# A change to a kernel

A Trainium2 kernel in raw Bass. Each change is traced through the code before it is run; then its result is given, and at the end why.

## The inputs

From the reference program:

~~~python
kernel_name = 'mk_flamingo_gated_d2_seqx_r4_67ae4e'
~~~

The reference program's inputs, by name, type and shape:

~~~text
x: float32 [16, 128, 256]
ctx_1024: float32 [16, 128, 256]
mask_BxS_ik0: int32 [16, 128]
g_xattn: float32 [2]
g_ffn: float32 [2]
L0_xattn_Wq: float32 [256, 256]
L0_xattn_bq: float32 [256]
L0_xattn_Wk: float32 [256, 256]
L0_xattn_bk: float32 [256]
L0_xattn_Wv: float32 [256, 256]
L0_xattn_bv: float32 [256]
L0_xattn_Wo: float32 [256, 256]
L0_xattn_bo: float32 [256]
L0_ffn_Wg: float32 [16, 256]
L0_ffn_W1: float32 [16, 256, 256]
L0_ffn_W2: float32 [16, 128, 256]
L0_ffn_Ws1: float32 [256, 512]
L0_ffn_Ws2: float32 [256, 256]
L1_xattn_Wq: float32 [256, 256]
L1_xattn_bq: float32 [256]
L1_xattn_Wk: float32 [256, 256]
L1_xattn_bk: float32 [256]
L1_xattn_Wv: float32 [256, 256]
L1_xattn_bv: float32 [256]
L1_xattn_Wo: float32 [256, 256]
L1_xattn_bo: float32 [256]
L1_ffn_router_w: float32 [256, 8]
L1_ffn_router_b: float32 [8]
L1_ffn_W1: float32 [8, 256, 1024]
L1_ffn_b1: float32 [8, 1024]
L1_ffn_W2: float32 [8, 1024, 256]
L1_ffn_b2: float32 [8, 256]
~~~

## The kernel

This version passes the check below. Parts that the changes do not touch are left out, as marked.

~~~python
from contextlib import ExitStack
import concourse.bass as bass
from concourse import mybir
F32 = mybir.dt.float32
BF16 = mybir.dt.bfloat16
I32 = mybir.dt.int32
U16 = mybir.dt.uint16
ALU = mybir.AluOpType
ACT = mybir.ActivationFunctionType
AX = mybir.AxisListType
P = 128
T = 16
D = 256
KT = D // P
# ... lines 15 to 20 left out
STAIR = 96 + P
WORK = 11472
# ... lines 23 to 34 left out
TAG = 4
SLAB = (KT * 2 * F0 + D, F1 + (F1 // P // 2) * D)
class Tile:
    def __init__(self, r, off, unroll=2):
        self.r, self.off, self.unroll = r, off, unroll
    def plus(self, k):
        return Tile(self.r, self.off + k, self.unroll)
    @property
    def v(self):
        return self.unroll * self.r + self.off
    @property
    def par(self):
        return self.off % 2
    @property
    def half(self):
        return self.unroll // 2 * self.r + self.off // 2
    @property
    def quarter(self):
        assert self.unroll == 4
        return self.r + self.off // 4
def at(ap, i):
    return ap[:, bass.ds(i, 1), :].rearrange("p a d -> p (a d)")
def need(eng, sem, v):
    if isinstance(v, int) and v <= 0:
        return
    eng.wait_ge(sem, v)
def known(eng, t, offsets):
    if not isinstance(t.v, int):
        for k in offsets:
            eng.lower_val(t.v + k)
def column(ap, first, r, last, width):
    return ap[:, first:first + last + width][:, bass.ds(r, width)]
class Experts:
# ... lines 68 to 71 left out
    def bounded(self, value, scale):
        return self.nc.s_assert_within(value, 0, self.most * scale,
                                       skip_runtime_bounds_check_because="the table holds expert numbers, clamped when it is made")
    def fetch(self, table, j):
        self.eng.reg_load(self.loaded, table[0:1, bass.ds(j.v, 4)])
# ... lines 77 to 80 left out
    def last(self, scale, back=1):
        return self.bounded(self.eng.snap(self.kept[back - 1]), scale)
class Gate:
    def __init__(self, eng, passed):
        self.eng, self.passed, self.count, self.trips = eng, passed, 0, 1
    def __call__(self, *waits):
        for sem, v in waits:
            need(self.eng, sem, v)
        if not all(isinstance(v, int) for _, v in waits):
            self.eng.sem_inc(self.passed, 1)
            self.count += self.trips
    def close(self):
        if self.count:
# ... lines 94 to 100 stand in the diff
        return [(step, half, step) for half in range(2)]
    if step < 8:
        return [(step + step // 7, half, T + step) for half in range(2)]
    return [ALONE[step]] if step in ALONE else []
def inside(t, k):
# ... lines 106 to 117 stand in the diff
def tiles(eng, n, first, last, step, gate=None, unroll=2):
    trips = (n - first - last) // unroll
    assert first + unroll * trips + last == n
    for i in range(first):
        step(Tile(0, i, unroll))
    if gate:
        gate.trips = trips
    if trips:
        with eng.Fori(0, trips) as r:
            for i in range(unroll):
                step(Tile(r, first + i, unroll))
    if gate:
        gate.trips = 1
    for i in range(n - last, n):
        step(Tile(0, i, unroll))
def build(nc, A, out):
    with ExitStack() as ctx:
        def sb(name, shape, dt=F32):
            return ctx.enter_context(nc.sbuf_tensor(name, shape, dt))
        def sem(name):
            return ctx.enter_context(nc.semaphore(name))
        def sem2(name):
            return [sem(f"{name}{i}") for i in range(2)]
# ... lines 141 to 165 left out
        blank = sb("blank", [P, 2 * D + 2 * TAG], BF16)
# ... lines 167 to 183 left out
        work = sb("work", [P, WORK])
        used = [0]
        def part(cols):
            v = work[:, used[0]:used[0] + cols]
            used[0] += cols
# ... lines 189 to 191 left out
        stage = part(SLAB[1])
        shared_cols = used[0]
        kbd = [part(KT * 2 * P).rearrange("p (m a t) -> p m a t", m=KT, a=2) for _ in range(2)]
        probT = [part(GH * P) for _ in range(4)]
        qT = [part(KT * P) for _ in range(2)]
        vpad = [part(H // 2 * VB) for _ in range(2)]
        ctxT = [part(KT * P) for _ in range(2)]
        oT = part(KT * P)
# ... lines 200 to 210 stand in the diff
        used[0] = shared_cols
        rtmp = [part(48 * 16) for _ in range(4)]
        rsmall = part(16 * T)
        used[0] = shared_cols - SLAB[1]
# ... lines 215 to 218 left out
        assert used[0] <= shared_cols
        used[0] = 0
        rows_tagged = [part(2 * (D + TAG)) for _ in range(2)]
# ... lines 222 to 224 left out
        row_tags = [v.rearrange("p (i d) -> p i d", i=2)[:, :, D:D + TAG] for v in rows_tagged]
# ... lines 226 to 232 left out
        assert F0 * 2 == D
# ... lines 234 to 238 left out
        assert used[0] <= WORK
        n = T * SLAB[0]
        both1 = arena[:].rearrange("p (s h f) -> p s h f", s=T, h=2)
        whi = [arena[:, 0:n].rearrange("p (s f) -> p s f", s=T), both1[:, :, 0, :]]
        wlo = [arena[:, n:2 * n].rearrange("p (s f) -> p s f", s=T), both1[:, :, 1, :]]
        o = 2 * T * SLAB[0]
        xT = arena[:, o:o + T * 4 * P].rearrange("p (t c) -> p t c", t=T)
        o += T * 4 * P
        NS = KT * 2 * FS + KT * D
        shi, slo = arena[:, o:o + NS], arena[:, o + NS:o + 2 * NS]
        o += 2 * NS
        sstage = arena[:, o:o + 2 * NS].bitcast(F32)
        o += 2 * NS
        logit = arena[:, o:o + 2 * T * 16].bitcast(F32)
        assert o <= 10 * 2 * SLAB[1]
        o = 6 * 2 * SLAB[1]
        qmask = arena[:, o:o + 2 * T * P].bitcast(I32)
        bias32 = arena[:, o + 2 * T * P:o + 2 * T * P + 8 * D].bitcast(F32)
        o = 7 * 2 * SLAB[1] + SLAB[1]
# ... lines 258 to 270 left out
        xg = [nc.dram_tensor(f"xg{L}", [EXPERTS[L] * REGION + SPARE[L] * P, w], dt, kind="Internal").ap()
              for L, (w, dt) in enumerate(((2 * D, BF16), (D + TAG, I32)))]
        y = nc.dram_tensor("y0", [SLOT_TILES[0] * P, D], F32, kind="Internal").ap()
        const_in = sem("const_in")
        cf_in, cb_in, stairs_in, gate_in, mask_in = sem("cf_in"), sem("cb_in"), sem("stairs_in"), sem("gate_in"), sem("mask_in")
        wat_in = {n: sem("wat_in_" + n) for n in "qkvo"}
        bv_in = sem("bv_in")
        ctx_in, x_in = sem2("ctx_in"), sem2("x_in")
        stage_in = sem2("stage_in")
        sw_in = sem("sw_in")
        zero_set, zero_out = sem("zero_set"), sem("zero_out")
        set_ok, half_set = sem("set_ok"), sem("half_set")
        ones_ok = sem("ones_ok")
        st_ok, mv_ok, ve_ok, rstd_ok, xn_ok, pe_T, xnT_ok = (
            sem2(s) for s in ("st_ok", "mv_ok", "ve_ok", "rstd_ok", "xn_ok", "pe_T", "xnT_ok"))
        pe_k, pe_v, pe_q = sem("pe_k"), sem("pe_v"), sem("pe_q")
        k_ok, v_ok, q_ok = sem("k_ok"), sem("v_ok"), sem("q_ok")
        bias_ok, row_ok, qrow_ok = sem("bias_ok"), sem("row_ok"), sem("qrow_ok")
        pe_s, mx_ok, mh_ok, ml_ok, pe_mt, mt_ok = (sem(s) for s in ("pe_s", "mx_ok", "mh_ok", "ml_ok", "pe_mt", "mt_ok"))
# ... lines 290 to 296 stand in the diff
        picked, both_ok, pe_rank, rank_read, pair_ok = (
            sem(s) for s in ("picked", "both_ok", "pe_rank", "rank_read", "pair_ok"))
        expo_ok, m_ok, slot_ok, tail_ok = (sem(s) for s in ("expo_ok", "m_ok", "slot_ok", "tail_ok"))
        tail_out = sem2("tail_out")
        xthi_ok, xt_ok, index_ok = sem("xthi_ok"), sem("xt_ok"), sem("index_ok")
        scattered = sem2("scattered")
        sh_up, sh_sig, sh_h, sh_hi, sh_lo, sh_dn, sh_x = (
            sem("sh_" + s) for s in ("up", "sig", "h", "hi", "lo", "dn", "x"))
        sws_ok = sem("sws_ok")
        ex = [{s: sem(f"ex{L}_{s}") for s in
               ("rows0", "rows1", "pe_rT", "rT", "up", "upb", "sig", "h", "ha", "hi", "lo", "dn", "y") + (() if L else ("out0", "out1"))}
              for L in range(2)]
        got = sem("got")
        blank_ok, code_ok, less_ok, fade_ok, tag_ok = (sem(s) for s in ("blank_ok", "code_ok", "less_ok", "fade_ok", "tag_ok"))
        tags_read, same_ok, inverse_ok, weight_ok, scaled = (
            sem(s) for s in ("tags_read", "same_ok", "inverse_ok", "weight_ok", "scaled"))
        added = [sem(f"added{i}") for i in range(4)]
        half_ok, cx_ok = sem("half_ok"), sem("cx_ok")
        now_ok = sem("now_ok")
        b2_in = sem("b2_in")
        stored = sem2("stored")
        gate_sem = {e: sem("gate_" + e) for e in ("act", "dve", "pe", "pool", "sp")}
        def fill_tails(eng, L, first, n, done):
            regs = [eng.alloc_register(f"tail{L}_{first}_{i}") for i in range(4)]
            for e in range(first, first + n, 4):
                eng.reg_load(regs, tail[0:1, e:e + 4])
                for r in regs:
                    after = nc.s_assert_within(eng.snap(r), 0, EXPERTS[L] * REGION - P,
                                               skip_runtime_bounds_check_because="a region has P rows more than tokens")
                    eng.dma_start(xg[L][bass.ds(after, P), :], blank[:].bitcast(I32) if L else zeros).then_inc(done, 16)
        block = ctx.enter_context(nc.Block())
        @block.sync
        def _(sp):
            small = [(wr[:].rearrange("p k e -> p (k e)"), A["wr"]), (b1[:], A["b1"]),
                     (rb[:], A["L1_ffn_router_b"].partition_broadcast(P))]
            assert len(small) == SMALL
            def load_x(t):
                sp.dma_start(at(x, t.v), A["x"][bass.ds(t.v, 1)].rearrange("a p d -> (a p) d")).then_inc(x_in[t.par], 16)
            def load_ctx(L, t):
                n = t.plus(T * L)
                need(sp, pe_v, n.v - 1)
                sp.dma_start(ctxT[t.par], A["ctxT"][bass.ds(t.v, 1)].rearrange("a p d -> (a p) d")).then_inc(ctx_in[t.par], 16)
            def load_stage(L, step):
                for tile, half, n in staged(L, step):
# ... lines 341 to 352 stand in the diff
            def store(t):
                need(sp, x_ok, t.v + T + 1)
                sp.dma_start(out[bass.ds(t.v * P, P), :], at(x, t.v)).then_inc(stored[t.par], 16)
            def load_bias(L):
                need(sp, bias_ok, 2 * L)
                sp.dma_start(bias32, A[f"bias{L}"].partition_broadcast(P)).then_inc(bv_in, 16)
            load_x(Tile(0, 0))
            sp.dma_start(cf[:], A["cf"]).then_inc(cf_in, 16)
# ... lines 361 to 363 left out
            sp.dma_start(cb[:].bitcast(U16), A["cb"]).then_inc(cb_in, 16)
            sp.dma_start(stairs.bitcast(U16), A["stairs"]).then_inc(stairs_in, 16)
            load_wat(0, "q")
            sp.dma_start(gates[:], A["gates"].partition_broadcast(P)).then_inc(gate_in, 16)
# ... lines 368 to 374 left out
            for L in range(2):
# ... lines 376 to 381 left out
                def attend(t, L=L):
                    if not isinstance(t.v, int) or t.v + 2 < T:
# ... lines 384 to 389 left out
                    if L == 0 and t.v in AHEAD:
                        load_ahead_stage(t.v)
                    if L == 0 and t.v == 3:
                        sp.dma_start(sstage, A["shared_w"]).then_inc(sw_in, 16)
                    some = SPARE[L] * P // T
                    if isinstance(t.v, int) and t.v == 0:
                        sp.wait_ge(zero_set, 1)
                    if L and isinstance(t.v, int) and t.v == 0:
# ... lines 398 to 400 left out
                    if L and inside(t, -3):
# ... lines 402 to 406 left out
                sp.wait_ge(x_ok, T * (L + 1))
# ... lines 408 to 420 left out
                def row_of(J, i, L=L):
                    r = sp.value_load(tile_row[0:1, bass.ds(2 * J.v + i, 1)])
                    return nc.s_assert_within(r, 0, EXPERTS[L] * REGION + (SPARE[L] - 1) * P,
                                              skip_runtime_bounds_check_because="the table is clamped when it is made")
                def load_rows(J, L=L, s=s, row_of=row_of):
                    if L and not isinstance(J.v, int):
# ... lines 427 to 431 left out
                    for i in range(2):
                        sp.dma_start((rows_in if L else rows0)[J.par][:, i, :], xg[L][bass.ds(row_of(J, i), P), :]).then_inc(s[f"rows{J.par}"], 16)
                def load_ahead(J, L=L, load_rows=load_rows):
                    if not isinstance(J.v, int) or J.v + 2 < SLOT_TILES[L] // 2:
# ... lines 436 to 438 left out
                if L == 0:
                    sp.wait_ge(sh_up, T)
                    load_bias(1)
                    sp.dma_start(qmask, A["qmask"].partition_broadcast(P)).then_inc(mask_in, 16)
                if L:
                    sp.wait_ge(code_ok, 1)
                    sp.dma_start(b2, A["L1_ffn_b2"].rearrange("e d -> (e d)").partition_broadcast(P).rearrange("p (e d) -> p e d", e=8)).then_inc(b2_in, 16)
# ... lines 446 to 449 left out
        def _(pool):
# ... lines 451 to 454 left out
            pool.memset(blank[:, 2 * D:2 * D + 2 * TAG], 0.0).then_inc(half_set, 1)
# ... lines 456 to 459 left out
            def split_lo(L, step):
                for tile, half, n in staged(L, step):
                    c = slab_half(L, half)
                    pool.wait_ge(hi_ok[half], n + 1)
                    if L and tile == 7:
# ... lines 465 to 474 stand in the diff
                pool.tensor_tensor(slo[:, c], sstage[:, c], shi[:, c], ALU.subtract).then_inc(sws_ok, 1)
            def fetch(t):
                gate((got, 32 * t.v), (cx_ok, t.v))
                pool.tensor_copy(slot_now[:].unsqueeze(2), slot[:, :, bass.ds(t.v, 1)]).then_inc(now_ok, 1)
                gate((now_ok, t.v + 1))
                for c in range(2):
                    pool.indirect_dma_start(ygot[c], None, y,
                                            bass.IndirectOffsetOnAxis(ap=slot_now[:, c:c + 1], axis=0)).then_inc(got, 16)
            def low_rows(L, t):
                n = t.plus(T * L)
                gate((xshi_ok, n.v + 1))
                pool.tensor_tensor(xs[t.par][:, D:2 * D], xr, xs[t.par][:, 0:D], ALU.subtract).then_inc(xs_ok, 1)
            def low_turned(t):
                need(pool, xnT_ok[1], t.v + 1)
                gate((xthi_ok, t.v + 1))
                pool.tensor_tensor(at(xT, t.v)[:, KT * P:], xnT[2 + t.par], at(xT, t.v)[:, 0:KT * P], ALU.subtract).then_inc(xt_ok, 1)
            def shared_low(t):
                pool.wait_ge(sh_hi, t.v + 1)
                pool.tensor_tensor(sh_hlo[t.par], sh_hid[t.par], sh_hhi[t.par], ALU.subtract).then_inc(sh_lo, 1)
            def scatter(L, t):
                n = t.plus(T * L)
                gate((xs_ok, n.v + 1), (pair_ok, n.half + 1))
                if L:
                    pool.wait_ge(tag_ok, t.v + 1)
                for c in range(2):
                    pool.indirect_dma_start(xg[L], bass.IndirectOffsetOnAxis(ap=slot_pair[:, c, t.v % 4:t.v % 4 + 1], axis=0),
                                            xs_tagged[t.par].bitcast(I32) if L else xs[t.par][:, 0:2 * D], None).then_inc(scattered[t.par], 16)
            def store_y(J):
                s = ex[0]
                n = min(2, RUN_TILES[0] - 2 * J.v) if isinstance(J.v, int) else 2
# ... lines 505 to 513 left out
            for L in range(2):
                if L:
# ... lines 516 to 520 left out
                    fetch(Tile(0, 0))
                    pool.wait_ge(bias_ok, 4)
                    pool.wait_ge(qrow_ok, 1)
                power(0, Tile(0, T * L))
                if L:
                    fetch(Tile(0, 1))
                power(0, Tile(0, T * L + 1))
# ... lines 528 to 534 stand in the diff
                        if L == 0 and t.v - 1 in AHEAD:
# ... lines 536 to 552 stand in the diff
                    if L == 0:
# ... lines 554 to 566 stand in the diff
            for o in stored:
                pool.wait_ge(o, 16 * T // 2)
            for j in range(RUN_TILES[1]):
                add_rows(j)
            for i, o in enumerate(added):
# ... lines 572 to 574 left out
        def _(act):
            gate = Gate(act, gate_sem["act"])
            def keys(L, t):
# ... lines 578 to 580 left out
                for a in range(2):
                    i = act.activation(kbd[t.par][:, :, a, :], bank[6][:, 0:D].rearrange("p (m t) -> p m t", m=KT), ACT.Copy,
                                       scale=parity[:, a:a + 1])
                i.then_inc(k_ok, 1)
            def values(L, t):
                n = t.plus(T * L)
                need(act, pe_v, n.v + 1)
                if inside(t, 1):
                    need(act, pe_k, n.v + 2)
                need(act, pe_pv, n.v - 1)
                act.activation(vpad[t.par].rearrange("p (n c w) -> p n c w", c=3, w=HD)[:, :, 0:3:2, :],
                               bank[6][:, D:2 * D].rearrange("p (n c w) -> p n c w", c=2, w=HD), ACT.Copy).then_inc(v_ok, 1)
            def queries(t):
                need(act, pe_q, t.v + 1)
                need(act, pe_e, 4 * t.v - 4)
                act.activation(qT[t.par], bank[6][:, 0:D], ACT.Copy, scale=1.0 / 4).then_inc(q_ok, 1)
            def xnT_copy(w, L, t):
# ... lines 598 to 600 left out
                if w == 0 and inside(t, -4):
                    need(act, pe_T[1], n.v - 3)
                if w and L == 0:
                    need(act, xt_ok, t.v - 1)
                    gate((pe_T[1], t.v + 1))
                    act.activation(at(xT, t.v)[:, 0:KT * P], bank[5][:, D:2 * D], ACT.Copy).then_inc(xthi_ok, 1)
# ... lines 607 to 612 stand in the diff
                need(act, xr_ok, n.v + 1)
                act.activation(xs[t.par][:, 0:D], xr, ACT.Copy).then_inc(xshi_ok, 1)
                if L:
                    act.wait_ge(fade_ok, t.half + 1)
                    act.activation(xs_tagged[t.par][:, D:D + TAG], tags[:, t.v, :], ACT.Copy).then_inc(tag_ok, 1)
            def max_copy(L, t):
# ... lines 619 to 621 left out
                act.activation(mT, bank[5][:, D:D + P // 2].bitcast(BF16), ACT.Copy).then_inc(mt_ok, 1)
# ... lines 623 to 634 left out
                        need(act, pe_pv, n.v)
                    act.activation(probT[i], bank[i][:], ACT.Exp).then_inc(exp_ok, 1)
            def shared_gate(t):
                need(act, sh_up, t.v + 1)
# ... lines 639 to 645 stand in the diff
                need(act, sh_h, t.v + 1)
                need(act, sh_dn, t.v - 1)
                act.activation(sh_hhi[t.par], sh_hid[t.par], ACT.Copy).then_inc(sh_hi, 1)
            def shared(pair):
                for q in pair:
                    shared_gate(q)
                for q in pair:
                    shared_high(q)
            def split_hi(L, tile, half, n):
                c = slab_half(L, half)
                act.wait_ge(stage_in[half], 16 * (n + 1))
                if L and tile in (6, 7):
                    act.wait_ge(qrow_ok, 1)
# ... lines 659 to 667 stand in the diff
            for L in range(2):
                act.add_instruction(mybir.InstLoadActFuncSet(name=nc.get_next_instruction_name(), act_func_set_id=LN_EXP, ins=[], outs=[]))
                if L == 0:
                    xnT_copy(0, L, Tile(0, 0))
                keys(L, Tile(0, 0))
                if L:
                    xnT_copy(0, L, Tile(0, 0))
                else:
                    queries(Tile(0, 0))
                def fade(k):
# ... lines 678 to 684 stand in the diff
                        xnT_copy(1, L, t.plus(-3))
                    if t.v == T + 1:
                        xnT_copy(1, L, t.plus(-2))
                    if inside(t, 1):
                        keys(L, t.plus(1))
                    if inside(t, 0):
                        values(L, t)
                    if L == 0 and t.v == T:
# ... lines 693 to 707 stand in the diff
                        queries(t.plus(1))
                    if inside(t, 0):
                        max_copy(L, t)
                        for k in rows:
                            high_rows(L, k)
                        exps(L, t)
                        for i, job in enumerate(staged(L, t.v)):
                            split_hi(L, *job)
                            if t.v == T - 1 and i == 0:
# ... lines 717 to 725 stand in the diff
                    fill_tails(act, 1, EXPERTS[1] // 2, EXPERTS[1] // 2, tail_out[1])
                if L == 0:
                    for i, pair in enumerate(LEFT):
                        shared(pair)
                        if i == 0:
                            high_rows(L, Tile(0, T - 1))
# ... lines 732 to 737 left out
                def turn(j, s=s, L=L):
                    need(act, s["pe_rT"], j.v + 1)
                    need(act, s["upb" if L else "up"], j.v - 3)
                    act.activation(rowsT[j.off % 4], bank[j.par][:, 0:2 * P].bitcast(BF16), ACT.Copy).then_inc(s["rT"], 1)
                def expert0(j, s=s):
# ... lines 743 to 748 left out
                    if not isinstance(j.v, int) or j.v + 2 < RUN_TILES[0]:
# ... lines 750 to 752 left out
                    act.activation(hid0_hi[q], hid0[q], ACT.Copy).then_inc(s["hi"], 1)
                experts, number = Experts(nc, act, "act_expert", L), []
                def expert1(j, s=s, experts=experts, number=number):
                    if not isinstance(j.v, int) or j.v + 2 < RUN_TILES[1]:
                        turn(j.plus(2))
                    if j.off % 4 == 0:
                        known(act, j, range(-3, 7))
                        experts.fetch(tile_expert, j)
# ... lines 761 to 770 left out
                    act.activation(hid_hi[j.off % 4], hid[j.par], ACT.Copy).then_inc(s["hi"], 1)
# ... lines 772 to 777 left out
        def _(dve):
# ... lines 779 to 802 left out
            def scores(L, t):
# ... lines 804 to 814 left out
                dve.scalar_tensor_tensor(out=to[:, :, GH:2 * GH], in0=rowmax, scalar=-1.0, in1=to[:, :, 0:GH], op0=ALU.mult,
                                         op1=ALU.subtract).then_inc(ml_ok, 1)
# ... lines 817 to 830 left out
            def residual(L, t):
                n = t.plus(T * L)
                need(dve, pe_o, n.v + 1)
                dve.tensor_tensor(at(x, t.v), bank[7][:, 0:D], at(x, t.v), ALU.add).then_inc(x_ok, 1)
            def bias_high(L, half):
# ... lines 836 to 842 left out
                dve.tensor_tensor(bias32[:, c], bias32[:, c], bias3[:, c], ALU.subtract).then_inc(dve_link, 1)
# ... lines 844 to 851 left out
            def combine(t):
                need(dve, got, 32 * (t.v + 1))
                for c, done in enumerate((half_ok, cx_ok)):
                    dve.scalar_tensor_tensor(out=at(x, t.v), in0=ygot[c], scalar=gsel[:, c, bass.ds(t.v, 1)],
                                             in1=at(x, t.v), op0=ALU.mult, op1=ALU.add).then_inc(done, 1)
                    if c == 0:
                        need(dve, half_ok, t.v + 1)
            def logits(L, t):
                n, E = t.plus(T * L), EXPERTS[L]
                pair = chosen(L)[0][:, t.par, :]
                need(dve, pe_lg, n.v + 1)
                if L == 0:
                    dve.tensor_scalar(pair, bank[7][:, D:D + E], 0.0, None, ALU.add)
                    dve.tensor_scalar(at(logit.rearrange("p (t e) -> p t e", t=T), t.v), bank[7][:, D:D + E], 0.0, None,
                                      ALU.add).then_inc(lg_ok, 1)
                else:
                    dve.tensor_tensor(pair, bank[7][:, D:D + E], rb[:], ALU.add).then_inc(lg_ok, 1)
            def choose(L, t, part):
                n, E = t.plus(T * L), EXPERTS[L]
                pair, rest, tmp, ohs, prod, both, m, m3, r = chosen(L)
                oh, at4, rank = ohs[t.v // 2 % 2], t.v % 4, tmp
# ... lines 873 to 875 left out
                if part < 2:
# ... lines 877 to 888 left out
                    else:
                        dve.tensor_tensor(both.rearrange("p (t e) -> p t e", t=2), oh[:, 0], oh[:, 1], ALU.add).then_inc(both_ok, 1)
                        if L:
                            need(dve, fade_ok, t.half)
                            dve.tensor_tensor(less, m[:, 1, :], m[:, 0, :], ALU.subtract).then_inc(less_ok, 1)
# ... lines 894 to 912 left out
            def shared_low(t):
                need(dve, sh_hi, t.v + 1)
                dve.tensor_tensor(sh_hlo[t.par], sh_hid[t.par], sh_hhi[t.par], ALU.subtract).then_inc(sh_lo, 1)
# ... lines 916 to 920 left out
            def shared(pair):
                for q in pair:
                    shared_h(q)
                for q in pair:
                    if q.v >= 2:
                        shared_x(q.plus(-2))
                for q in pair:
                    if q.v < LEFT[0][0].v:
                        shared_low(q)
            for L in range(2):
# ... lines 931 to 973 left out
                def attend(t, L=L, loaded=loaded):
                    def last(k, *parts):
                        for part in parts:
# ... lines 977 to 982 stand in the diff
                        divide(L, t.plus(-1))
                    if L and inside(t, 2):
                        combine(t.plus(2))
                    if inside(t, 2):
                        moments(0, L, t.plus(2), loaded(t.plus(2)))
                    if inside(t, -2) and t.v < T:
# ... lines 989 to 1026 stand in the diff
                    elif t.v == T + 2:
                        last(14, 2, 3)
                        if L == 0:
                            shared(pair_of(6))
# ... lines 1031 to 1036 left out
                link(dve.tensor_tensor(count, taken[:, 0:E], region[:, 0:E], ALU.subtract))
# ... lines 1038 to 1042 left out
                step, a = 1, 0
                while step < E:
                    dve.tensor_copy(ends[1 - a][:, 0:step], ends[a][:, 0:step])
                    link(dve.tensor_tensor(ends[1 - a][:, step:E], ends[a][:, step:E], ends[a][:, 0:E - step], ALU.add))
                    step, a = 2 * step, 1 - a
                if L == 0:
                    shared(LEFT[0])
# ... lines 1050 to 1060 left out
                if L:
                    for k in range(LATE, T):
                        dve.wait_ge(xshi_ok, T + k + 1)
                        dve.tensor_tensor(xs[k % 2][:, D:2 * D], xr, xs[k % 2][:, 0:D], ALU.subtract).then_inc(xs_ok, 1)
# ... lines 1065 to 1068 left out
                def weights_begin(L=L, E=E, small=small):
                    dve.tensor_tensor(small[1], best[:, 1, :], best[:, 0, :], ALU.subtract).then_inc(m_ok, 1)
                    if L == 0:
                        dve.tensor_tensor(rtmp[0][:, 0:T * E].rearrange("p (t e) -> p t e", t=T),
                                          logit.rearrange("p (t e) -> p t e", t=T),
                                          best[:, 0, :].unsqueeze(2).to_broadcast([P, T, E]), ALU.subtract).then_inc(m_ok, 1)
# ... lines 1075 to 1089 left out
                def slots_end(L=L, skip=before_row(3)):
                    link(dve.tensor_reduce(rtmp[0][:, 640:640 + 2 * T], skip, AX.X, ALU.add))
                    dve.tensor_tensor(slot[:].rearrange("p c t -> p (c t)"), row[:].rearrange("p c t -> p (c t)"), rtmp[0][:, 640:640 + 2 * T],
                                      ALU.subtract).then_inc(index_ok, 1)
# ... lines 1094 to 1121 left out
                def weigh(j, s=s):
                    which, code, fade = (row_tags[j.off // 2 % 2][:, :, k] for k in range(3))
# ... lines 1124 to 1128 left out
                    dve.tensor_scalar(inv, fade, 1.0, None, ALU.add).then_inc(inverse_ok, 1)
                    need(dve, same_ok, j.half + 1)
                    dve.tensor_tensor(weight[:, c], same, fade, ALU.max).then_inc(tags_read, 1)
# ... lines 1132 to 1136 left out
                def expert0(j, s=s, result=result):
# ... lines 1138 to 1147 left out
                    dve.tensor_tensor(hid0_lo[q], hid0[q], hid0_hi[q], ALU.subtract).then_inc(s["lo"], 1)
                def expert1(j, s=s, result=result, experts=experts, number=number):
# ... lines 1150 to 1169 left out
                    dve.tensor_tensor(hid_lo[j.off % 4], hid[j.par], hid_hi[j.off % 4], ALU.subtract).then_inc(s["lo"], 1)
# ... lines 1171 to 1184 left out
        def _(pe):
# ... lines 1186 to 1222 left out
            def hide(turned, last):
                for b in range(4):
                    for i in range(4):
                        first = turned * STAIR + 96 - 32 * b
# ... lines 1227 to 1285 left out
            def bank7_read(L, residuals, routed, ranked):
                need(pe, x_ok, T * L + residuals)
                need(pe, lg_ok, T * L + routed)
                need(pe, rank_read, T // 2 * L + ranked)
# ... lines 1290 to 1295 left out
            def rank(L, t):
                n, E = t.plus(T * L), EXPERTS[L]
                both = chosen(L)[5]
                need(pe, both_ok, n.half + 1)
                ranks, totals = bank[7][:, D + 32:D + 32 + 2 * E], bank[7][:, D + 96:D + 96 + E]
                pe.matmul(ranks, earlier, both, start=True, stop=False, skip_group_check=True)
                pe.matmul(ranks[:, E:2 * E], onesb, both[:, 0:E], start=False, stop=True, skip_group_check=True)
                pe.matmul(totals, onesb, both[:, 0:E], start=True, stop=False, skip_group_check=True)
                i = pe.matmul(totals, onesb, both[:, E:2 * E], start=False, stop=True, skip_group_check=True)
                i.then_inc(pe_rank, 1)
            def route(L, t):
                n, E, e0 = t.plus(T * L), EXPERTS[L], 16 * L
                need(pe, xnT_ok[1], n.v + 1)
                for k in range(KT):
                    i = pe.matmul(bank[7][:, D:D + E], xnT[2 + t.par][:, k * P:(k + 1) * P], wr[:, k, e0:e0 + E],
                                  start=(k == 0), stop=(k == KT - 1))
                i.then_inc(pe_lg, 1)
# ... lines 1313 to 1317 left out
            w2h, w2l = (w[:, KT * 2 * FS:].rearrange("p (k f) -> p k f", k=KT) for w in (shi, slo))
            def shared_down(t):
                need(pe, sh_lo, t.v + 1)
                need(pe, sh_x, t.v - 1)
                for k in range(KT):
                    f = slice(k * P, (k + 1) * P)
                    for q, (a, b) in enumerate(((sh_hhi, w2h), (sh_hlo, w2h), (sh_hhi, w2l))):
# ... lines 1325 to 1327 left out
            def shared_up(t):
                if t.v == 0:
                    pe.wait_ge(sws_ok, 3)
# ... lines 1331 to 1334 left out
                for m in range(4):
                    for k in range(KT):
                        hi, lo = xt[:, k * P:(k + 1) * P], xt[:, (KT + k) * P:(KT + k + 1) * P]
                        f = slice(m * P, (m + 1) * P)
                        for q, (w, v) in enumerate(((w1h, hi), (w1h, lo), (w1l, hi))):
# ... lines 1340 to 1342 left out
            def shared(t):
                shared_up(t)
                if t.v >= 2:
                    shared_down(t.plus(-2))
            pe.wait_ge(zero_set, 1)
            for L in range(2):
# ... lines 1349 to 1372 left out
                def attend(t, L=L):
                    v = t.v
                    if inside(t, 0):
                        score(L, t)
                    if inside(t, -1) and v < T:
# ... lines 1378 to 1383 stand in the diff
                        less_max(L, t)
                    if inside(t, 1):
                        proj_v(L, t.plus(1))
                    if L == 0 and v == T:
# ... lines 1388 to 1394 stand in the diff
                        need(pe, mt_ok, t.plus(T * L).v + 1)
                        turn_x(0, L, t.plus(2))
                    if inside(t, -2):
                        need(pe, mt_ok, min(v + 1, T) + T * L)
                        if v >= T:
                            need(pe, xnT_ok[1], v - 2 + T * L)
# ... lines 1401 to 1414 stand in the diff
                                shared(q)
# ... lines 1416 to 1426 stand in the diff
                    elif v == T + 2:
                        if L == 0:
                            shared(Tile(0, 6))
                        bank7_read(L, T, 16, 7)
                        rank(L, Tile(0, 14))
                        if L == 0:
                            shared(Tile(0, 7))
                tiles(pe, T + LAG, T + LAG, 0, attend)
                if L == 0:
                    for pair in LEFT:
                        for q in pair:
                            shared(q)
                    for q in LEFT[-1]:
# ... lines 1440 to 1445 left out
                def turn_rows(j, s=s, rows=rows1 if L else rows0):
                    J = j.off % 4 // 2
                    need(pe, s[f"rows{J}"], 32 * (j.quarter + 1))
                    need(pe, s["rT"], j.v - 1)
                    to = bank[j.par][:, 0:2 * P].bitcast(BF16)
                    for c in range(4):
                        i = pe.transpose(to[:, c * P:(c + 1) * P], rows[J][:, j.par, c * P:(c + 1) * P], identb)
                    i.then_inc(s["pe_rT"], 1)
                slabs = SLAB[L] * (1 + 3 * L)
                most = (EXPERTS[L] - 1) * slabs
                apart = SLAB[1] if L else T * SLAB[0]
                w_hi, w_lo = arena[:, 0:65536 - SLAB[1]], arena[:, apart:65536]
                def up(e, j, L, m, k, to):
                    c = m * P + k * (2 * SLAB[1] if L else 2 * F0)
                    hi, lo = (rowsT[j.off % 4][:, i * P:(i + 1) * P] for i in (k, KT + k))
                    for q, (w, v) in enumerate(((w_hi, hi), (w_hi, lo), (w_lo, hi))):
# ... lines 1462 to 1464 left out
                def aim_up(e, L, m, k):
                    c = m * P + k * (2 * SLAB[1] if L else 2 * F0)
                    for w in (w_hi, w_lo):
                        pe.lower_ap(column(w, c, e, most, P), for_matmul_weights=True)
                def aim_down(e, k, L=L):
                    c = k // 4 * 2 * SLAB[1] + F1 + (k % 4) * D if L else KT * 2 * F0
                    for w in (w_hi, w_lo):
                        pe.lower_ap(column(w, c, e, most, D))
                def down(e, j, k, L=L):
# ... lines 1474 to 1476 left out
                    else:
                        nk, c = F1 // P, k // 4 * 2 * SLAB[1] + F1 + (k % 4) * D
                        a_hi, a_lo = (v[j.off % 4][:, k * P:(k + 1) * P] for v in (hid_hi, hid_lo))
                    for q, (a, w) in enumerate(((a_hi, w_hi), (a_lo, w_hi), (a_hi, w_lo))):
# ... lines 1481 to 1569 left out
    for L in range(2):
# ... lines 1571 to 1574 left out
    for L in range(2):
# ... lines 1576 to 1611 left out
~~~

## The check

Each version is built for the chip and then run in the instruction-level simulator with its race detector on. The run must end, and the outputs must be finite and agree with the reference within bounds. A version can fail by a data race, a semaphore race, a deadlock, NaN or inf, wrong values, a read of memory that it has not written, or a refusal by the build. The simulator fills memory that was never written with NaN and refuses most reads of bytes that still belong to an earlier tile.

## Change 1, to the kernel above

~~~diff
--- before.py
+++ after.py
@@ -94,7 +94,9 @@
             self.eng.wait_ge(self.passed, self.count)
 def slab_half(L, half):
     return slice(half * SLAB[L] // 2, (half + 1) * SLAB[L] // 2)
-AHEAD = {step: (10 + k // 2, k % 2, k) for k, step in enumerate((0, 1, 2, 3, 4, 8, 9, 10, 11, 12, 13, 14))}
+AHEAD = {}
+for k in range(12):
+    AHEAD.setdefault(k // 2 if k < 10 else k - 3, []).append((10 + k // 2, k % 2, k))
 ALONE = {9: (9, 0, T + 8), 11: (9, 1, T + 8), 13: (7, 0, T + 9), 15: (7, 1, T + 9)}
 def staged(L, step):
     if L == 0:
@@ -106,12 +108,13 @@
     return not isinstance(t.v, int) or 0 <= t.v + k < T
 def step_is(t, *steps):
     return isinstance(t.v, int) and t.v in steps
-LATE = 13
-ROWS_LAST = {16: (9, 10), 17: (11, 12), 18: (13, 14, 15)}
-def rows_at(t):
-    if t.v in ROWS_LAST:
-        return [Tile(0, k) for k in ROWS_LAST[t.v]]
-    return [t.plus(-7)] if inside(t, -7) else []
+LATE = 14
+MADE_LAST = {16: (10, 11), 17: (12, 13), 18: (14, 15)}
+SENT_LAST = {16: (9, 10), 17: (11, 12), 18: (13, 14, 15)}
+def rows_made(t):
+    return [Tile(0, k) for k in MADE_LAST[t.v]] if t.v in MADE_LAST else [t.plus(-6)] if t.v >= 6 else []
+def rows_sent(t):
+    return [Tile(0, k) for k in SENT_LAST[t.v]] if t.v in SENT_LAST else [t.plus(-7)] if t.v >= 7 else []
 def pair_of(q):
     return [Tile(0, q), Tile(0, q + 1)]
 LEFT = [[Tile(0, q), Tile(0, q + 1)] for q in range(8, T, 2)]
@@ -200,11 +203,15 @@
         rsum = part(D)
         rowmax = bank[0][:, 0:H].rearrange("p (i c) -> p i c", i=4)
         mT, mrow = (part(P // 2).bitcast(BF16) for _ in range(2))
+        first = used[0]
+        aside = [stage[:, slab_half(1, 1)], work[:, first:first + SLAB[1] // 2]]
         ygot = [part(D) for _ in range(2)]
         xr = part(D)
         xs_tagged = [part(D + TAG) for _ in range(2)]
         xs = [v.bitcast(BF16) for v in xs_tagged]
+        assert used[0] >= first + SLAB[1] // 2
         tags = part(T * TAG).rearrange("p (t k) -> p t k", t=T)
+        assert T * TAG == 64
         less = part(2)
         stairs = part(STAIR).bitcast(BF16)
         assert used[0] <= WORK
@@ -290,7 +297,7 @@
         pe_e, exp_ok, pe_pv = sem("pe_e"), sem("exp_ok"), sem("pe_pv")
         ln_ok, rs_ok, o_ok, pe_o, x_ok = (sem(s) for s in ("ln_ok", "rs_ok", "o_ok", "pe_o", "x_ok"))
         hi_ok, lo_ok = sem2("hi_ok"), sem2("lo_ok")
-        ahead_in, ahead_hi, ahead_lo = sem("ahead_in"), sem("ahead_hi"), sem("ahead_lo")
+        ahead_in, ahead_hi, ahead_lo = sem2("ahead_in"), sem2("ahead_hi"), sem2("ahead_lo")
         pe_lg, lg_ok, kept_ok, xr_ok, xshi_ok, xs_ok = (
             sem(s) for s in ("pe_lg", "lg_ok", "kept_ok", "xr_ok", "xshi_ok", "xs_ok"))
         dve_link = sem("dve_link")
@@ -341,12 +348,13 @@
                     c = slab_half(L, half)
                     need(sp, lo_ok[half], n)
                     if L:
-                        sp.wait_ge(ahead_lo, len(AHEAD))
+                        for done in ahead_lo:
+                            sp.wait_ge(done, 6)
                     sp.dma_start(stage[:, c], A[f"slab{L}"][tile][:, c]).then_inc(stage_in[half], 16)
             def load_ahead_stage(step):
-                tile, half, k = AHEAD[step]
-                need(sp, ahead_lo, k)
-                sp.dma_start(stage[:, slab_half(1, 1)], A["slab1"][tile][:, slab_half(1, half)]).then_inc(ahead_in, 16)
+                for tile, half, k in AHEAD[step]:
+                    need(sp, ahead_lo[k % 2], k // 2)
+                    sp.dma_start(aside[k % 2], A["slab1"][tile][:, slab_half(1, half)]).then_inc(ahead_in[k % 2], 16)
             def load_wat(L, n):
                 i = "qkvo".index(n)
                 sp.dma_start(wat[:, i].rearrange("p k d -> p (k d)"), A[f"wat{L}"][i]).then_inc(wat_in[n], 16)
@@ -465,10 +473,10 @@
                         pool.wait_ge(q_ok, T + T // 2 * (half + 1))
                     pool.tensor_tensor(wlo[L][:, tile, c], stage[:, c], whi[L][:, tile, c], ALU.subtract).then_inc(lo_ok[half], 1)
             def split_ahead(step):
-                tile, half, k = AHEAD[step]
-                c = slab_half(1, half)
-                pool.wait_ge(ahead_hi, k + 1)
-                pool.tensor_tensor(wlo[1][:, tile, c], stage[:, slab_half(1, 1)], whi[1][:, tile, c], ALU.subtract).then_inc(ahead_lo, 1)
+                for tile, half, k in AHEAD[step]:
+                    c = slab_half(1, half)
+                    pool.wait_ge(ahead_hi[k % 2], k // 2 + 1)
+                    pool.tensor_tensor(wlo[1][:, tile, c], aside[k % 2], whi[1][:, tile, c], ALU.subtract).then_inc(ahead_lo[k % 2], 1)
             def split_shared(half):
                 c = slice(half * NS // 2, (half + 1) * NS // 2)
                 pool.wait_ge(sws_ok, 1)
@@ -528,7 +536,7 @@
                 if L:
                     fetch(Tile(0, 2))
                 def attend(t, L=L):
-                    rows = rows_at(t)
+                    made, sent = rows_made(t), rows_sent(t)
                     if inside(t, -1) and t.v < T:
                         pool.wait_ge(pe_s, 4 * (T * L + t.v) + 1)
                         split_lo(L, t.v - 1)
@@ -536,17 +544,20 @@
                             split_ahead(t.v - 1)
                         if L == 0 and t.v in (6, 7):
                             split_shared(t.v - 6)
+                    if t.v < T:
+                        for k in sent:
+                            scatter(L, k)
+                    if L and inside(t, 3):
+                        fetch(t.plus(3))
                     if inside(t, 2):
                         power(0, t.plus(T * L + 2))
                     if inside(t, -2) and t.v < T:
                         power(1, t.plus(T * L - 2))
                     if t.v == T:
                         power(1, t.plus(T * L - 1))
-                    for k in rows[:1]:
-                        if not (L and k.v >= LATE):
+                    if t.v < T:
+                        for k in made:
                             low_rows(L, k)
-                    if L and inside(t, 3):
-                        fetch(t.plus(3))
                     if t.v == T - 1:
                         power(1, t.plus(T * L - 1))
                         split_lo(L, t.v)
@@ -554,13 +565,16 @@
                         for k in {T: (13, 14), T + 1: (15,)}.get(t.v, (t.v - 3,)):
                             if 0 <= k < T:
                                 low_turned(Tile(0, k))
-                    for i, k in enumerate(rows):
-                        if i and not (L and k.v >= LATE):
-                            low_rows(L, k)
-                        scatter(L, k)
-                        if L == 0 and t.v == T + 2:
-                            for q in LEFT[i] + (LEFT[i + 1] if i == 2 else []):
-                                shared_low(q)
+                    if t.v >= T:
+                        for i, k in enumerate(sent):
+                            if k.v >= made[0].v and not (L and k.v >= LATE):
+                                low_rows(L, k)
+                            scatter(L, k)
+                            if L == 0 and t.v == T + 2:
+                                for q in LEFT[i] + (LEFT[i + 1] if i == 2 else []):
+                                    shared_low(q)
+                        if sent[-1].v < made[-1].v and not (L and made[-1].v >= LATE):
+                            low_rows(L, made[-1])
                 tiles(pool, T + LAG, T + LAG, 0, attend, gate)
                 if L == 0:
                     tiles(pool, SLOT_TILES[0] // 2, 2, 2, store_y)
@@ -607,6 +621,8 @@
                 act.activation(xnT[2 * w + t.par], bank[5][:, w * D:(w + 1) * D], ACT.Copy).then_inc(xnT_ok[w], 1)
             def high_rows(L, t):
                 n = t.plus(T * L)
+                if n.v == 0:
+                    act.wait_ge(ahead_lo[1], 5)
                 gate((kept_ok, 2 * n.v + 2), (xs_ok, n.v), (scattered[t.par], 32 * n.half))
                 act.activation(xr, at(x, t.v), ACT.Identity, scale=kept_rstd[:, bass.ds(t.v, 1)],
                                bias=kept_shift[:, bass.ds(t.v, 1)]).then_inc(xr_ok, 1)
@@ -639,7 +655,8 @@
                 if t.v == 0:
                     for done in lo_ok:
                         act.wait_ge(done, T)
-                    act.wait_ge(ahead_lo, len(AHEAD))
+                    for done in ahead_lo:
+                        act.wait_ge(done, 6)
                 need(act, sh_h, t.v - 1)
                 act.activation(sh_act[t.par], bank[t.par][:, 2 * P:4 * P], ACT.Silu).then_inc(sh_sig, 1)
             def shared_high(t):
@@ -659,9 +676,9 @@
                     act.wait_ge(bias_ok, 4)
                 act.activation(whi[L][:, tile, c], stage[:, c], ACT.Copy).then_inc(hi_ok[half], 1)
             def split_ahead(step):
-                tile, half, k = AHEAD[step]
-                act.wait_ge(ahead_in, 16 * (k + 1))
-                act.activation(whi[1][:, tile, slab_half(1, half)], stage[:, slab_half(1, 1)], ACT.Copy).then_inc(ahead_hi, 1)
+                for tile, half, k in AHEAD[step]:
+                    act.wait_ge(ahead_in[k % 2], 16 * (k // 2 + 1))
+                    act.activation(whi[1][:, tile, slab_half(1, half)], aside[k % 2], ACT.Copy).then_inc(ahead_hi[k % 2], 1)
             act.wait_ge(gate_in, 16)
             act.activation(tgate[:], gates[:], ACT.Tanh).then_inc(set_ok, 1)
             act.wait_ge(cf_in, 16)
@@ -678,7 +695,7 @@
                     need(act, less_ok, k // 2 + 1)
                     act.activation(tags[:, k:k + 2, 2], less, ACT.Exp).then_inc(fade_ok, 1)
                 def attend(t, L=L):
-                    rows = rows_at(t)
+                    rows = rows_made(t)
                     if inside(t, 1):
                         xnT_copy(0, L, t.plus(1))
                     if inside(t, -3) and t.v < T + 1:
@@ -693,15 +710,16 @@
                         shared(pair_of(0))
                     if t.v == T:
                         xnT_copy(1, L, t.plus(-2))
-                    if L and t.v >= 7 and (t.v % 2 or t.v >= T):
-                        fade({T: 10, T + 1: 12, T + 2: 14}.get(t.v, t.v - 7))
-                    last = 0 if t.v < T else len(rows) if L else 1
-                    for k in rows[:last]:
-                        high_rows(L, k)
+                    if L and t.v >= 6 and (t.v % 2 == 0 or t.v >= T):
+                        fade({T: 10, T + 1: 12, T + 2: 14}.get(t.v, t.v - 6))
+                    if L and t.v >= T:
+                        for k in rows:
+                            high_rows(L, k)
                     if L == 0 and t.v >= T:
+                        high_rows(L, rows[0])
                         shared(pair_of(2 * (t.v - T) + 2))
-                        for k in rows[1:2]:
-                            high_rows(L, k)
+                        if rows[1].v < T - 1:
+                            high_rows(L, rows[1])
                     if inside(t, -1) and t.v < T:
                         inverse_sums(L, t.plus(-1))
                     if L == 0 and inside(t, 1):
@@ -717,9 +735,6 @@
                                 inverse_sums(L, t)
                         if L == 0 and t.v in AHEAD:
                             split_ahead(t.v)
-                    if L == 0 and isinstance(t.v, int) and t.v == 5:
-                        act.wait_ge(sw_in, 16)
-                        act.activation(shi, sstage, ACT.Copy).then_inc(sws_ok, 1)
                 tiles(act, T + LAG, T + LAG, 0, attend, gate)
                 if L:
                     act.wait_ge(tail_ok, 2)
@@ -977,6 +992,10 @@
                             choose(L, Tile(0, k), part)
                     if inside(t, 0):
                         scores(L, t)
+                    if t.v <= T and inside(t, -3):
+                        logits(L, t.plus(-3))
+                    if t.v % 2 == 0 and 6 <= t.v <= T:
+                        last(t.v - 6, 2)
                     if L and inside(t, 1):
                         queries(t.plus(1))
                     if inside(t, -1) and t.v < T:
@@ -989,38 +1008,32 @@
                         moments(1, L, t.plus(-2), (x_ok, t.v + T * L - 1))
                     if inside(t, 2):
                         normalise(0, L, t.plus(2))
+                    if inside(t, -1):
+                        residual(L, t.plus(-1))
                     if inside(t, -2) and t.v < T:
                         normalise(1, L, t.plus(-2))
-                    if inside(t, -1):
-                        residual(L, t.plus(-1))
                     if step_is(t, T - 1, T):
                         moments(1, L, t.plus(-1), (x_ok, t.v + T * L))
                     if L == 0 and t.v == T:
                         shared(pair_of(0))
-                    if t.v < T:
-                        if t.v % 2 and t.v >= 5:
-                            last(t.v - 5, 0)
-                        if t.v % 2 == 0 and t.v >= 6:
-                            last(t.v - 6, 1)
+                    if t.v % 2 == 0 and 6 <= t.v <= T:
+                        last(t.v - 6, 3)
+                    if t.v % 2 == 0 and 4 <= t.v <= T:
+                        last(t.v - 4, 0)
+                    if t.v % 2 and 5 <= t.v < T:
+                        last(t.v - 5, 1)
                     if step_is(t, T - 1, T):
                         normalise(1, L, t.plus(-1))
                     if t.v == T - 1:
                         divide(L, t)
-                    if t.v <= T and inside(t, -3):
-                        logits(L, t.plus(-3))
-                    if t.v < T and t.v % 2 and t.v >= 7:
-                        last(t.v - 7, 2, 3)
-                    if t.v == T - 1:
-                        last(10, 1)
-                    elif t.v == T:
-                        last(10, 2, 3)
-                        last(12, 0, 1)
+                    if t.v == T:
+                        last(12, 1)
                         if L == 0:
                             shared(pair_of(2))
                         logits(L, t.plus(-2))
                     elif t.v == T + 1:
+                        logits(L, t.plus(-2))
                         last(12, 2, 3)
-                        logits(L, t.plus(-2))
                         if L == 0:
                             shared(pair_of(4))
                         last(14, 0, 1)
@@ -1378,6 +1391,11 @@
                         weigh_v(L, t.plus(-1))
                     if inside(t, 1):
                         proj_q(L, t.plus(1))
+                    if v <= T and inside(t, -3):
+                        bank7_read(L, v - 1, v - 3, max(0, (v - 5) // 2))
+                        if v % 2 == 0 and v >= 6:
+                            rank(L, t.plus(-6))
+                        route(L, t.plus(-3))
                     if inside(t, 0):
                         turn_max(L, t)
                         score_turned(L, t)
@@ -1388,7 +1406,7 @@
                         for q in pair_of(0):
                             shared(q)
                     if inside(t, -1):
-                        bank7_read(L, v - 1, max(0, v - 3), max(0, (v - 6) // 2))
+                        bank7_read(L, v - 1, max(0, v - 2), max(0, (v - 4) // 2))
                         proj_o(L, t.plus(-1))
                     if inside(t, 2):
                         proj_k(L, t.plus(2))
@@ -1401,14 +1419,6 @@
                         turn_x(1, L, t.plus(-2))
                     if v == T - 1:
                         weigh_v(L, t)
-                    if inside(t, -1):
-                        need(pe, x_ok, v + T * L)
-                    if v % 2 and 7 <= v < T:
-                        rank(L, t.plus(-7))
-                    if v == T:
-                        rank(L, Tile(0, 10))
-                    if v <= T and inside(t, -3):
-                        route(L, t.plus(-3))
                     if v == T:
                         if L == 0:
                             for q in pair_of(2):
@@ -1416,11 +1426,10 @@
                         bank7_read(L, T, 14, 6)
                         route(L, t.plus(-2))
                     elif v == T + 1:
+                        if L == 0:
+                            shared(Tile(0, 4))
                         bank7_read(L, T, 15, 6)
                         rank(L, Tile(0, 12))
-                        if L == 0:
-                            shared(Tile(0, 4))
-                        bank7_read(L, T, 15, 7)
                         route(L, t.plus(-2))
                         if L == 0:
                             shared(Tile(0, 5))
~~~

### Trace

1. Hunks in order.
 - `AHEAD`: becomes step -> list of (tile, half, k), 12 entries.
 - `LATE`, `rows_made`, `rows_sent`: rows are made at lag 6 and sent at lag 7.
 - `aside`: two float buffers, upper `stage` and a window of `work` over `ygot`, `xr`, `xs_tagged`; asserts added.
 - `ahead_in/hi/lo`: become pairs.
 - SP: `load_stage` and `load_ahead_stage` wait on the pairs.
 - Pool: `split_ahead` loops; `scatter` and `fetch` move before `power`; `low_rows` uses `made`; the tail is rearranged.
 - Act: `high_rows` waits `ahead_lo[1] >= 5` at n = 0; `shared_gate` waits on both of the pair; `split_ahead` loops; `fade` and `high_rows` move one step earlier; the block at t = 5 with `sw_in`, `shi`, `sws_ok` is deleted.
 - DVE: `logits`, `last`, `residual` reordered (bank 7).
 - PE: `rank` and `route` move before `turn_max`; `bank7_read` counts change; one `x_ok` wait goes.

2. The AHEAD table. k = 0..9 go to steps 0..4, two each; k = 10 goes to step 7 and k = 11 to step 8. Tiles 10..15 with halves 0 and 1 are all covered once, as before. Each parity has six jobs (0,2,..,10 and 1,3,..,11), which matches the waits for 6.

3. Handshake at the first trips. SP at step 0 issues k = 0 and 1 with `need(..., 0)`, which returns. Act waits `ahead_in[0] >= 16` and `ahead_in[1] >= 16`, and increments each `ahead_hi`. Pool at t = 1 calls `split_ahead(0)`, waits for 1 on each, and increments each `ahead_lo`. SP at step 1 waits for 1 on each. One DMA is in flight per semaphore, because each reload waits for the Pool read of its buffer, and that read follows Act's wait on the earlier load. At step 4, k = 8 and 9 wait for 4; Pool at t = 5 brings each to 5. This closes.

4. Bytes of `aside`. `both1` divides `arena` into 16 x 2 slabs and `w_hi` ends at `65536 - SLAB[1]`; with 65536 columns this gives SLAB[1] = 2048, so a half is 1024 floats. F0 = 128 (from `F0 * 2 == D`) gives SLAB[0] = 4*128 + 256 = 768. Layer 0's stage uses columns 0..767 and `aside[0]` uses 1024..2047: disjoint. `aside[1]` covers `ygot` (512), `xr` (256) and the first 256 floats of `xs_tagged[0]`; the three parts add up to 512 + 256 + 520 = 1288, so the assert holds. The `tags` assert is 16*4 = 64.

5. Does `aside[1]` stay clear of `xr`? In layer 0 the first writer of `xr` is `high_rows(0, 0)` at t = 6, after `act.wait_ge(ahead_lo[1], 5)`. That covers k = 1,3,5,7,9. k = 11 is also odd: at step 8 SP waits only `need(sp, ahead_lo[1], 5)`, already met, and issues a DMA into `aside[1]`. By then rows 0, 1 and 2 are being made in `xr`, and rows 0 and 2 also in `xs[0]`. Nothing printed orders that DMA against `act.activation(xr, ...)` or Pool's subtraction. This is a data race if step 8 is reached.

6. The deleted Act block. It held
 `act.wait_ge(sw_in, 16)`
 `act.activation(shi, sstage, ACT.Copy).then_inc(sws_ok, 1)`.
 Is the copy made anywhere else? No added line in the diff contains `shi` or `sws_ok`. The remaining uses of `sws_ok` are `pool.wait_ge(sws_ok, 1)`, then `pool.tensor_tensor(slo[:, c], sstage[:, c], shi[:, c], ALU.subtract).then_inc(sws_ok, 1)`, called for halves 0 and 1, and PE's `pe.wait_ge(sws_ok, 3)`.

7. Could an omitted line supply the first increment? The passing count is Act 1 + Pool 2 = 3, which is exactly PE's threshold, and omitted lines are unchanged. A hidden fourth increment would have let PE's wait for 3 pass with one half of `slo` possibly unwritten. Nothing printed suggests one, so `sws_ok` stays 0.

8. Pool at L = 0, t = 6. `wait_ge(pe_s, 4*6+1)` is met by PE's scores. `split_lo(0, 5)` runs. 5 is not in AHEAD. `if L == 0 and t.v in (6, 7): split_shared(0)` reaches `pool.wait_ge(sws_ok, 1)` with the value 0. The only other increments come after this same wait on this same queue. Pool stops there for good.

9. Spread of the stop. `low_rows(0, 0)` stands after that wait at t = 6, so `xs_ok` stays 0. Act's `high_rows` at t = 6 passes with `xs_ok >= 0`. At t = 7 its gate needs `xs_ok >= 1` and blocks. `lo_ok` is 6 per half (tiles 0..5). SP's stage load for n = 7 needs `lo_ok[half] >= 7`, which `split_lo(6)` on Pool would give at t = 7, so SP blocks as well.

10. Is the race of step 5 met before this? `load_ahead_stage(8)` belongs to SP's t = 8. The exact call line of `load_stage` is left out, but Act needs slab 7 at its t = 7, so its load likely comes no later than SP's own t = 7. SP therefore blocks on `lo_ok >= 7` before k = 11 is issued. The hang is met first.

11. Does anything earlier than t = 6 break in the reordered DVE and PE code? DVE: `logits(0)` at t = 3 and `logits(1)` at t = 4 precede `last(0, 0)` at t = 4; `last(0, 1)` at t = 5 gives `both_ok` = 1. PE at v = 6 runs `bank7_read(L, 5, 3, 0)` and then `rank(0)`, which waits `both_ok >= 1`. DVE's `last(0, 2)` at t = 6 reads the ranks, after `logits(3)`. PE's `route(3)` follows `rank(0)` and depends on `xnT_ok[1] >= 4`, from work of t = 5. `x_ok >= 5` comes from `residual(4)` at t = 5. No cycle appears. At v = 8, `bank7_read` asks `rank_read >= 1`, supplied by rank 0's reader at t = 6.

12. Pool's scatter order. `scatter(0)` at t = 7 needs `pair_ok >= 1` from `last(0, 3)` at t = 6 and `xs_ok >= 1`; the first closes, and the second is lost only through step 8. In the tail, made 10,11 with sent 9,10 and so on makes each row before its scatter: at t = 16 row 10 is made before it is sent, and row 11 after the loop. `LATE` = 14 leaves layer 1 rows 14 and 15 to DVE's `range(LATE, T)`.

13. Weighing. Two faults stand: the lost `shi` copy, whose signal Pool awaits at t = 6 on every schedule, and the k = 11 DMA into the `xr` window at step 8. The first stops Pool, then Act and SP, before the second can be issued. The forecast is a deadlock at `pool.wait_ge(sws_ok, 1)`.

Verdict before the run: it deadlocks (chance of passing: 2 in 100).

### Result

The version deadlocked.

~~~text
DeadlockException: Deadlock detected!
simulate(): machine quiescent with 13 timeline(s) still parked — deadlock:
  Core 0: PL waits for an instruction of its own.
  The program has branches, so an instruction said to be still to come may never run.
  Core 0: PL is stuck at I-917 (TensorTensor, kernel.py:483): sws_ok (Sem200) is 0 and must be >= 1. PL I-917 (TensorTensor, kernel.py:483) would add 1, but PL is stuck at it; 1 more instruction would add to it.
  Core 0: PE is stuck at I-8499 (Matmult, kernel.py:1203): xn_ok0 (Sem131) is 8 and must be >= 9. DVE I-4486 (TensorScalarPtr, kernel.py:812) would add 1, but comes 1 instruction after I-4485, where DVE is stuck; 23 more instructions would add to it.
  Core 0: DVE is stuck at I-4485 (EventSemaphore, just before kernel.py:812): rstd_ok0 (Sem129) is 8 and must be >= 9. PL I-919 (TensorTensor, kernel.py:467) would add 1, but comes 1 instruction after
~~~

## Trying a fix

Steps 6 to 8 found it: PL I-917 is `split_shared`, at `sws_ok` 0 for want of Act's deleted `shi` copy, and DVE's wait on `rstd_ok0` follows. Restore the copy. Step 5's k = 11 also needs `aside[0]`, making the totals 7 and 5.

~~~diff
--- before.py
+++ after.py
@@ -97,5 +97,5 @@
 AHEAD = {}
 for k in range(12):
-    AHEAD.setdefault(k // 2 if k < 10 else k - 3, []).append((10 + k // 2, k % 2, k))
+    AHEAD.setdefault(k // 2 if k < 10 else k - 3, []).append((10 + k // 2, k % 2, k if k < 11 else 12))
 ALONE = {9: (9, 0, T + 8), 11: (9, 1, T + 8), 13: (7, 0, T + 9), 15: (7, 1, T + 9)}
 def staged(L, step):
@@ -349,6 +349,6 @@
                     need(sp, lo_ok[half], n)
                     if L:
-                        for done in ahead_lo:
-                            sp.wait_ge(done, 6)
+                        for done, jobs in zip(ahead_lo, (7, 5)):
+                            sp.wait_ge(done, jobs)
                     sp.dma_start(stage[:, c], A[f"slab{L}"][tile][:, c]).then_inc(stage_in[half], 16)
             def load_ahead_stage(step):
@@ -656,6 +656,6 @@
                     for done in lo_ok:
                         act.wait_ge(done, T)
-                    for done in ahead_lo:
-                        act.wait_ge(done, 6)
+                    for done, jobs in zip(ahead_lo, (7, 5)):
+                        act.wait_ge(done, jobs)
                 need(act, sh_h, t.v - 1)
                 act.activation(sh_act[t.par], bank[t.par][:, 2 * P:4 * P], ACT.Silu).then_inc(sh_sig, 1)
@@ -736,4 +736,7 @@
                         if L == 0 and t.v in AHEAD:
                             split_ahead(t.v)
+                    if L == 0 and isinstance(t.v, int) and t.v == 5:
+                        act.wait_ge(sw_in, 16)
+                        act.activation(shi, sstage, ACT.Copy).then_inc(sws_ok, 1)
                 tiles(act, T + LAG, T + LAG, 0, attend, gate)
                 if L:
~~~

Act's copy at t = 5 gives `sws_ok` 1 before Pool's step 6, and Pool's two halves bring it to PE's 3. Job number 12 puts the last slab half in `aside[0]`, loaded after `ahead_lo[0]` reaches 6 from Pool at t = 8; `aside[1]` then ends with five jobs, as `high_rows` awaits. The risk is a further race in the reordered bank 7 code or in left-out uses of the borrowed window; the printed counts there agree. Chance of passing: 80 in 100.

The patched version passed the check.

The run confirms that restoring Act's copy ends the deadlock and that the totals 7 and 5 are met; the patched version was not run on a chip. The patch cures the fault. It gives up a load of the last slab half into `aside[1]` beside the split in `aside[0]`. The three hunks for k = 11 were not tested alone. The message names PL I-919, a later Pool instruction, as the next increment that DVE lacks; that it belongs to `power` is inferred, because that body is left out.

## Why change 1 failed

The deciding rule comes from the code and the message: a queue cannot pass a wait whose remaining increments all stand behind it. Before the change, Act's copy at t = 5 stood ahead of Pool's wait and gave both the signal and the data that `slo` is computed from. A chip would hang too, since the Trainium skill on debugging hangs names unsatisfiable semaphore waits as a cause (not run).

The trace in hindsight. The forecast was right. Step 8 decided it, resting on step 6. The result settles step 7's doubt about a hidden increment: only PL I-917 and one more instruction would add.

Step 11 is false in "from work of t = 5": PE turns tile 3 at t = 5, but `xnT_ok[1]` reaches 4 through Act's `xnT_copy(1, L, t.plus(-3))` at t = 6. No cycle follows.

Step 9 missed the spread through `power`: DVE and PE stop at their t = 6, at the normalising and turning of tile 8. Its reason for Act is therefore doubtful. At t = 7 Act first calls `xnT_copy(0, L, t.plus(1))` for tile 8, whose transpose PE never makes, so Act should stop there, before the `xs_ok` gate of `high_rows` (the copy's own wait is left out, and the printed message ends before Act). Step 12 is wrong that only `xs_ok` is lost: `last(t.v - 6, 3)` stands after `normalise(0, L, t.plus(2))`, where DVE is stuck, so that `pair_ok` is lost in this run too.

Step 10 rested on the left-out call of `load_stage`; the run reports no race first, which fits. Step 11 also leaned on left-out parts of `choose`. Step 5's second fault, k = 11 loaded into the `xr` window at step 8, never showed in a run, because the deadlock came first. The patched version lacks it: that job takes the number 12 and goes to `aside[0]`, and the final waits become 7 and 5.

To carry over. When a change deletes a block that both writes a buffer and increments a semaphore, list every remaining wait and increment of that semaphore, and check that each wait can reach its count by increments that do not themselves stand behind it. Check also that each reader of the buffer still follows a write. When a job table is re-timed onto a borrowed window, compare the last entry's step with the first write by the window's owner, and check that the waits order every job in the window against the owner's use.
